# A change to a kernel

A Trainium2 kernel in raw Bass. Each change is traced through the code before it is run; then its result is given, and at the end why.

## The inputs

From the reference program:

~~~python
kernel_name = 'mk_conv_seq_d2_conv_nhwc384_r4_8acd6d'
~~~

The reference program's inputs, by name, type and shape:

~~~text
x: float32 [16, 16, 16, 96]
L0_conv_n1_g: float32 [96]
L0_conv_n1_b: float32 [96]
L0_conv_w_in: float32 [96, 192]
L0_conv_b_in: float32 [192]
L0_conv_k_conv: float32 [3, 3, 1, 192]
L0_conv_on_g: float32 [192]
L0_conv_on_b: float32 [192]
L0_conv_w_out: float32 [192, 96]
L0_conv_b_out: float32 [96]
L0_conv_n2_g: float32 [96]
L0_conv_n2_b: float32 [96]
L0_conv_w1: float32 [96, 384]
L0_conv_b1: float32 [384]
L0_conv_w2: float32 [384, 96]
L0_conv_b2: float32 [96]
L1_conv_norm1_scale: float32 [96]
L1_conv_norm1_bias: float32 [96]
L1_conv_Wu: float32 [96, 96]
L1_conv_bu: float32 [96]
L1_conv_Wg: float32 [96, 96]
L1_conv_bg: float32 [96]
L1_conv_A: float32 [96, 96]
L1_conv_norm2_scale: float32 [96]
L1_conv_norm2_bias: float32 [96]
L1_conv_mlp_w1: float32 [96, 384]
L1_conv_mlp_b1: float32 [384]
L1_conv_mlp_w2: float32 [384, 96]
L1_conv_mlp_b2: float32 [96]
~~~

## The kernel

This version passes the check below. Parts that the changes do not touch are left out, as marked.

~~~python
from contextlib import ExitStack
import concourse.bass as bass
from concourse import mybir
F32 = mybir.dt.float32
F32R = mybir.dt.float32r
ALU = mybir.AluOpType
ACT = mybir.ActivationFunctionType
IMAGES, SIDE, D = 16, 16, 96
INNER, HIDDEN, STEPS = 2 * D, 4 * D, 8
DECAY, GAIN = 0.6, 0.4
P = 128
TOKENS = SIDE * SIDE
TILES = IMAGES // 2
TILE = 2 * TOKENS
CHUNKS = TILE // P
HB = INNER - P
HJ = HIDDEN // P
ROW = SIDE + 2
IMG = (SIDE + 1) * ROW
BANK = 512
AT_A = BANK - IMG
AT_B = ROW + 2
TAPS = [(dy, dx) for dy in (-1, 0, 1) for dx in (-1, 0, 1)]
EPS0, EPS1 = 1e-5, 1e-6
QS = 2 * STEPS - 1
SEEDS = 2 * (STEPS - 1)
T_BANK = 0
# ... lines 28 to 45 stand in the diff
W0_EARLY = 576
W1 = {"Wu": (0, 96), "Wg": (96, 192), "A": (192, 288), "m1": (288, 672), "m2": (672, 960)}
def tile_known(t):
    return not isinstance(t, int) or 0 <= t < TILES
def peeled(i, k):
    return isinstance(i, int) and i == k
def is_last(t):
    return peeled(t, TILES - 1)
def wait(engine, sem, count):
    if not isinstance(count, int) or count > 0:
        engine.wait_ge(sem, count)
def build(nc, x, cols_d, rows_d, w0_d, w1_d, mix_d, ident_d, out):
    x_d = x.rearrange("(t i p) f -> t p i f", i=2, p=P)
    out_d = out.rearrange("(t i p) f -> t p i f", i=2, p=P)
    with ExitStack() as ctx:
        def sb(name, cols, dt=F32, rows=P):
            return ctx.enter_context(nc.sbuf_tensor(name, [rows, cols], dt))
# ... lines 63 to 70 stand in the diff
        w0 = sb("w0", 1248)
        w1 = sb("w1", 960)
        mix = sb("mix", 2 * TOKENS)
        ident = sb("ident", P)
# ... lines 75 to 81 stand in the diff
            ("wi_l", 384), ("w1_l", 384), ("m1_l", 384), ("w3_l", 288)))
        woA_f, woB_f = sb("woA_f", D), sb("woB_f", D)
# ... lines 84 to 90 stand in the diff
        def col(name, n=P):
            k = COLS.index(name)
            return cols[0:n, k:k + 1]
        x_all = sb("x_all", TILES * CHUNKS * D)
        st1, var1, rs1 = sb("st1", 12), sb("var1", 4), sb("rs1", 4)
        st2, var2, rs2, ng2 = sb("st2", 12), sb("var2", 4), sb("rs2", 4), sb("ng2", 4)
# ... lines 97 to 100 left out
        xn1, xn2, xn3, xn4 = (sb(f"xn{k}", CHUNKS * D) for k in (1, 2, 3, 4))
        xc1, xc2 = (sb(f"xc{k}", TILE) for k in (1, 2))
        xh1, xh2, xh3, xh4 = (sb(f"xh{k}", TILE, F32R) for k in (1, 2, 3, 4))
        xl1, xl2, xl3, xl4 = (sb(f"xl{k}", TILE, F32R) for k in (1, 2, 3, 4))
# ... lines 105 to 109 left out
        xb, x2 = sb("xb", CHUNKS * D), sb("x2", CHUNKS * D)
        hid = sb("hid", HJ * TILE)
        th, nu, vh, q = ([sb(f"{n}{k}", TILE) for k in range(2)] for n in ("th", "nu", "vh", "q"))
        h8 = sb("h8", TILE)
        x4, x4b, y = sb("x4", CHUNKS * D), sb("x4b", CHUNKS * D), sb("y", CHUNKS * D)
# ... lines 115 to 121 stand in the diff
            "bn2_step", "var2_ready", "ln2_step", "xn2_ready", "x2b_ready", "tr2_done", "x2_split", "x2_lo",
# ... lines 123 to 134 left out
        def run(engine, body0, body1, turn, head=lambda i: None):
# ... lines 136 to 151 left out
        def w_out_bank(t):
# ... lines 153 to 162 stand in the diff
        def image(p, at):
            return p[:, at:at + SIDE * ROW].rearrange("c (r w) -> c r w", w=ROW)[:, :, 0:SIDE]
        @block.sync
        def _(sp):
            sp.dma_start(x_tile(0).rearrange("p (i f) -> p i f", i=2), x_d[0]).then_inc(s["x_loaded"], 16)
            sp.dma_start(w0[:, 0:W0_EARLY], w0_d[:, 0:W0_EARLY]).then_inc(s["w0_loaded"], 16)
# ... lines 169 to 184 left out
        def _(pool):
# ... lines 186 to 194 stand in the diff
                pool.tensor_tensor(rs[:, :], var[:, :], power[:, :], ALU.pow).then_inc(step, 1)
            def minus_mean(ng, st, step):
                pool.tensor_tensor(ng[:, :], st[:, 1:12:3], minus[:, :], ALU.mult).then_inc(step, 1)
            def normalize(xn, v, ng, rs, ready):
                for k in range(CHUNKS):
                    pool.tensor_scalar(xn[:, k * D:(k + 1) * D], v[:, k * D:(k + 1) * D], ng[:, k:k + 1],
                                       rs[:, k:k + 1], ALU.add, ALU.mult).then_inc(ready, 1)
            def add_row(res, v, row, ready):
# ... lines 203 to 219 stand in the diff
                    split_low(xl2, xc2, xh2).then_inc(s["x2_lo"], 1)
                if tile_known(g):
                    add_row(x_tile(g), x2[:, :], rows[:, D:2 * D], s["x2b_ready"])
                if tile_known(n):
                    pool.wait_ge(s["var1_ready"], n + 1)
                    wait(pool, s["xn1_ready"], 4 * n)
# ... lines 226 to 236 left out
                if tile_known(m):
                    normalize(xn2, x2, ng2, rs2, s["xn2_ready"])
# ... lines 239 to 245 stand in the diff
                if tile_known(n):
# ... lines 247 to 269 left out
        def _(act):
            act.dma_start(cols[:, :], cols_d).then_inc(s["cols_loaded"], 16)
            act.dma_start(ident[:, :], ident_d).then_inc(s["ident_loaded"], 16)
            act.dma_start(rows[:, :], rows_d.broadcast_to([P, 3 * D])).then_inc(s["rows_loaded"], 16)
# ... lines 274 to 298 stand in the diff
                if 0 in parts:
                    wait(act, s["w2_done"], g)
                for j in parts:
                    act.wait_ge(s["hid_psum"], 3 * g + j + 1)
                    act.activation(hid[:, j * TILE:(j + 1) * TILE], bank[banks[j]][:, :], ACT.Gelu,
                                   bias=B[f"b1_{j}"]).then_inc(s["gelu_done"], 1)
# ... lines 305 to 310 left out
            def normalize1(n):
# ... lines 312 to 315 left out
                wait(act, s["trx_done"], n)
                xt = x_tile(n)
# ... lines 318 to 327 stand in the diff
                       .then_inc(s["tap0_done"], 1)
            def body0(i):
                n, f, m, g = i + 2, i + 1, i - 1, i - 2
                if tile_known(m):
                    for k in range(2):
# ... lines 333 to 335 left out
                        act.activation(local[:, k * 384:(k + 1) * 384], bank[4 + k][:, 0:384],
                                       ACT.Copy).then_inc(s["local_ready"], 1)
                if peeled(i, TILES):
                    split3(0)
                if tile_known(f):
# ... lines 341 to 349 stand in the diff
                    wait(act, s["hid_psum"], 3 * g)
                    split_high(xc2[0:D, :], xh2[0:D, :], ln2_bank(g)[0:D, :], s["x2_split"])
                if tile_known(m):
                    wait(act, s["mtr_done"], m)
                    wait(act, s["varm_ready"], m)
                    for a in range(2):
                        act.wait_ge(s["mix_done"], 2 * m + a + 1)
                        act.activation(mixed[:, a * 384:(a + 1) * 384], bank[4 + a][:, 0:384],
                                       ACT.Copy).then_inc(s["mixed_ready"], 1)
                if tile_known(m):
                    act.wait_ge(s["mtr_done"], m + 1)
                    wait(act, s["wout_done"], m)
                    act.activation(mcA[:, :], bank[4][:, :], ACT.Copy).then_inc(s["mc_ready"], 1)
# ... lines 363 to 369 stand in the diff
                    evac_ugv(0)
# ... lines 371 to 374 left out
                    gelu0(g, (6, 7, 6), (0, 1))
# ... lines 376 to 382 stand in the diff
                act.wait_ge(s["ugv_psum"], 3 * c + 1)
                wait(act, s["seeded"], SEEDS * (c - 1))
                act.activation(vh[c % 2][0:D, :], bank[v_bank][0:D, :], ACT.Identity,
                               bias=B["v_half"][0:D]).then_inc(s["ugv_ready"], 1)
# ... lines 387 to 411 left out
            def body1(i):
# ... lines 413 to 432 left out
                if tile_known(m):
# ... lines 434 to 436 left out
                    act.activation(xh4[0:D, :], bank[T_BANK][0:D, :], ACT.Copy).then_inc(s["x4_split"], 1)
# ... lines 438 to 440 left out
        @block.vector
# ... lines 442 to 533 stand in the diff
                dve.tensor_tensor(x_tile(e), psum[:, 0:384], x_tile(e), ALU.add).then_inc(s["x3_ready"], 1)
            def normalize(xn, v, st, rs, ready):
                for k in range(CHUNKS):
                    dve.tensor_scalar(xn[:, k * D:(k + 1) * D], v[:, k * D:(k + 1) * D],
                                      st[:, 3 * k + 1:3 * k + 2], rs[:, k:k + 1],
                                      ALU.subtract, ALU.mult).then_inc(ready, 1)
# ... lines 540 to 567 left out
            def body0(i):
                n, c, m, e = i + 2, i, i - 1, i - 3
                def tap(k, groups=(0, 1)):
                    if not tile_known(c):
                        return
                    for grp in groups:
                        acc, src = tap_views(c, k)[grp]
                        if k == 1:
                            dve.wait_ge(s["tap0_done"], 2 * c + 1 + grp)
                        else:
# ... lines 578 to 584 stand in the diff
                    wait(dve, s["ln1_step"], n)
                    stats(st1, var1, pairs(x_tile(n)), D, EPS0, s["bn1_step"], s["var1_ready"], n,
# ... lines 587 to 602 stand in the diff
                    if tile_known(m):
# ... lines 604 to 613 left out
                if tile_known(m):
                    dve.wait_ge(s["bnm_step"], 2 * m + 2)
                    dve.tensor_scalar(varm[:, :], stm[:, 2:12:3], 1.0 / INNER, EPS0, ALU.mult, ALU.add)\
                       .then_inc(s["varm_ready"], 1)
# ... lines 618 to 624 stand in the diff
                    wait(dve, s["xn2_ready"], 4 * m)
                    wait(dve, s["x2b_ready"], m)
                    dve.wait_ge(s["wout_done"], m + 1)
                    for k in range(CHUNKS):
                        at = 2 * (k % 2) + k // 2
                        dve.scalar_tensor_tensor(out=x2[:, k * D:(k + 1) * D], in0=w_out_bank(m)[:, k * D:(k + 1) * D],
                                                 scalar=rsm[:, at:at + 1], in1=xb[:, k * D:(k + 1) * D],
# ... lines 632 to 641 stand in the diff
                        dve.wait_ge(s["step_done"], SEEDS * c + 2 * k + h + 1)
# ... lines 643 to 709 left out
        def _(pe):
            def wc0(name, lo=0, hi=None, n=P):
                a, b = W0[name]
                return w0[0:n, a + lo:b if hi is None else a + hi]
# ... lines 714 to 759 stand in the diff
                pe.matmul(dst, wh, xh, start=first, stop=False)
                pe.matmul(dst, wh, xl, start=False, stop=False)
# ... lines 762 to 786 left out
            def ugv(f, k):
# ... lines 788 to 793 stand in the diff
                w = slice((2, 1, 0)[k] * D, ((2, 1, 0)[k] + 1) * D)
                three_passes(bank[vgu_bank(f)[k]][0:D, :], w3_h[0:D, w], w3_l[0:D, w],
# ... lines 796 to 813 left out
            def rec_step(c, k):
                if tile_known(c):
                    for h in range(2):
                        pe.wait_ge(s["seeded"], SEEDS * c + 2 * k + h + 1)
# ... lines 818 to 847 stand in the diff
                    wait(pe, s["mc_ready"], 2 * m)
                    for grp, parts in enumerate((((0, cA[m % 2], 0), (2, cA[m % 2], 2 * P + SIDE)),
                                                 ((1, cB[m % 2], 0),))):
                        pe.wait_ge(s["conv_step"], 16 * m + 15 + grp)
                        for k in range(2):
                            for part, acc, at in parts:
                                last = pe.transpose(bank[4 + k][:, part * P:(part + 1) * P],
# ... lines 855 to 871 stand in the diff
# ... lines 872 to 876 left out
                if tile_known(m):
# ... lines 878 to 880 left out
                    for a in range(2):
                        for k in range(2):
                            last = pe.matmul(bank[4 + a][:, 0:384],
# ... lines 884 to 897 stand in the diff
                    for im in range(2):
                        for a in range(2):
                            src = mixed[:, a * 384 + 2 * P * im:a * 384 + 2 * P * im + P]
# ... lines 901 to 909 left out
                if mlp1_now:
                    wait(pe, s["x3_ready"], g)
# ... lines 912 to 917 stand in the diff
                        pe.matmul(w_out_bank(m)[:, k * D:(k + 1) * D], mcA[:, k * P:(k + 1) * P], woA[:, :],
                                  start=True, stop=False)
                        last = pe.matmul(w_out_bank(m)[:, k * D:(k + 1) * D], mcB[:, a * P:(a + 1) * P],
                                         (woB0, woB1)[im][:, :], start=False, stop=True)
                    last.then_inc(s["wout_done"], 1)
                if peeled(i, TILES):
                    set_bits()
                if mlp1_now:
# ... lines 926 to 932 stand in the diff
                mlp2(last - 1, 0, bank[7])
# ... lines 934 to 1022 left out
def kernel(**inputs):
# ... lines 1024 to 1030 left out
    def put_inner(name, v):
        put(name.replace("?", "A"), v[:P])
# ... lines 1033 to 1039 stand in the diff
    for t in range(9):
# ... lines 1041 to 1044 left out
    rows = np.concatenate([a["L0_conv_b_out"], a["L0_conv_b2"], a["L1_conv_mlp_b2"]])[None, :]
    w0 = np.zeros((P, 1248), np.float32)
# ... lines 1047 to 1052 stand in the diff
    w0[:, 960:1248] = a["L0_conv_w2"].reshape(HJ, P, D).transpose(1, 0, 2).reshape(P, HJ * D)
    w1 = np.zeros((P, 960), np.float32)
# ... lines 1055 to 1059 left out
    at = np.arange(SIDE)
# ... lines 1061 to 1072 left out
~~~

## The check

Each version is built for the chip and then run in the instruction-level simulator with its race detector on. The run must end, and the outputs must be finite and agree with the reference within bounds. A version can fail by a data race, a semaphore race, a deadlock, NaN or inf, wrong values, a read of memory that it has not written, or a refusal by the build. The simulator fills memory that was never written with NaN and refuses most reads of bytes that still belong to an earlier tile.

## Change 1, to the kernel above

~~~diff
--- before.py
+++ after.py
@@ -28,18 +28,11 @@
 V_BANK = 6
 M1_BANK = (V_BANK, 7, 1)
 REC_BANK = (4, 2, 5, 3)
-PREP_LHS = 6
-PREP_WIN = 11
-PREP_WOUT = 15
-PREP_BIAS0 = 18
-PREP_BROW = 19
-PREP_WOC = 22
-PREP_W1 = 25
-PREP_WUT = 28
-PREP_BU = 29
-PREP_BG = 30
-PREP_ALL = PREP_BG + HJ
-COLS = (["n1_g", "n1_b", "b_inA", "b_inB"] + [f"kA{t}" for t in range(9)] + [f"kB{t}" for t in range(9)]
+P_BANKS = 5
+WO_COPIES = 5
+L1_COPIES = 9
+L1_HIGH = 7
+COLS = (["n1_g", "n1_b"] + [f"kA{t}" for t in range(9)] + [f"kB{t}" for t in range(9)]
         + ["on_gA", "on_gB", "on_bA", "on_bB", "n2_g", "n2_b", "b1_0", "b1_1", "b1_2",
            "s3", "c3", "bu", "bg", "s4", "c4", "m1_0", "m1_1", "m1_2"])
 W0 = {"w_in": (0, 384), "w_outA": (384, 480), "w_outB": (480, 576), "w1": (576, 960), "w2": (960, 1248)}
@@ -63,8 +56,10 @@
         def sem(name):
             return ctx.enter_context(nc.semaphore(name))
         pA = ctx.enter_context(nc.psum_tensor("pA", [P, 2 * BANK], F32))
-        bank = {b: ctx.enter_context(nc.psum_tensor(f"bank{b}", [P, 512], F32)) for b in (0, 1, 4, 5, 6, 7)}
+        pM = ctx.enter_context(nc.psum_tensor("pM", [P, 2 * BANK], F32))
+        bank = {b: ctx.enter_context(nc.psum_tensor(f"bank{b}", [P, 512], F32)) for b in (0, 1, 4, 5)}
         bank[2], bank[3] = pA[:, 0:BANK], pA[:, BANK:2 * BANK]
+        bank[6], bank[7] = pM[:, 0:BANK], pM[:, BANK:2 * BANK]
         pB = bank[1]
         cols = sb("cols", len(COLS))
         rows = sb("rows", 3 * D)
@@ -75,7 +70,7 @@
         ones = sb("ones", P)
         onbA, onbB = sb("onbA", P), sb("onbB", P)
         w1_f, m1_f, w3_f = sb("w1_f", 384), sb("m1_f", 384), sb("w3_f", 288)
-        lhs_w, lhs_bA, lhs_bB = sb("lhs_w", D + 1), sb("lhs_bA", D + 1), sb("lhs_bB", D + 1)
+        lhs_w = sb("lhs_w", D + 1)
         wi_h, w1_h, m1_h, w3_h = (sb(n, c, F32R) for n, c in (
             ("wi_h", 384), ("w1_h", 384), ("m1_h", 384), ("w3_h", 288)))
         wi_l, w1_l, m1_l, w3_l = (sb(n, c, F32R) for n, c in (
@@ -84,7 +79,7 @@
         woA, woB0, woB1 = sb("woA", D), sb("woB0", D), sb("woB1", D)
         a_i, a_half, wuT, wuai = sb("a_i", D), sb("a_half", D), sb("wuT", D), sb("wuai", D)
         bias = sb("bias", 16)
-        brow = sb("brow", D)
+        brow, brow_p, wo_mean = sb("brow", D), sb("brow_p", D), sb("wo_mean", D)
         B = {n: bias[:, k:k + 1] for k, n in enumerate(
             ["b1_0", "b1_1", "b1_2", "m1_0", "m1_1", "m1_2", "u", "g", "u_neg_half", "g_half",
              "v_half"])}
@@ -115,7 +110,9 @@
         hid1 = sb("hid1", HJ * TILE)
         s = {n: sem(n) for n in (
             "cols_loaded", "ident_loaded", "rows_loaded", "w0_loaded", "w0_rest_loaded", "mix_loaded",
-            "w1_loaded", "ones_set", "pads_zero", "prep", "prep_psum", "prep_high", "prep_low",
+            "w1_loaded", "ones_set", "pads_zero", "x_rows_set", "p_zero", "lhs_ready", "lhs_psum", "wi_ready",
+            "onb_ready", "wo_psum", "wo_copied", "wo_ready", "brow_ready", "w1_high", "w1_low",
+            "a_i_ready", "l1_psum", "l1_copied", "prep_high", "prep_low",
             "x_loaded", "bn1_step", "var1_ready", "ln1_step", "xn1_ready", "trx_done", "x1_split", "x1_lo",
             "p_psum", "tap0_done", "conv_step", "cT_done", "local_ready", "mix_done", "mixed_ready",
             "bnm_step", "varm_ready", "lnm_step", "mtr_done", "mc_ready", "wout_done", "xb_ready", "x2_ready",
@@ -153,10 +150,16 @@
             return bank[1 if t >= TILES - 1 else 0]
         def vgu_bank(t):
             return (2, 3, T_BANK) if peeled(t, 0) else M1_BANK
+        def scan_order(v):
+            return v[0:D, :].rearrange("c (i p a) -> c i a p", i=2, a=2)
+        def scan_psum():
+            return bank[0][0:D, :].rearrange("c (i a p) -> c i a p", i=2, a=2)
+        def p_home(c):
+            return pM if c == 1 else pA
         def tap_views(c, k):
             dy, dx = TAPS[k]
             atA, atB = AT_A + dy * ROW + dx, AT_B + dy * ROW + dx
-            shifted = (pA[:, atA:atA + (2 * SIDE + 1) * ROW], pB[:, atB:atB + SIDE * ROW])
+            shifted = (p_home(c)[:, atA:atA + (2 * SIDE + 1) * ROW], pB[:, atB:atB + SIDE * ROW])
             return [(acc[c % 2][:, :].rearrange("c (r w) -> c r w", w=SIDE),
                      src.rearrange("c (r w) -> c r w", w=ROW)[:, :, 0:SIDE])
                     for acc, src in zip((cA, cB), shifted)]
@@ -186,9 +189,20 @@
             pool.memset(ones[:, :], 1.0).then_inc(s["ones_set"], 1)
             for constant, value in ((power, -0.5), (minus, -1.0)):
                 pool.memset(constant[:, :], value).then_inc(s["ones_set"], 1)
-            for zeroed in (woB0, woB1, lhs_bA, lhs_bB):
+            for zeroed in (woB0, woB1):
                 pool.memset(zeroed[:, :], 0.0).then_inc(s["pads_zero"], 1)
             pool.wait_ge(s["ones_set"], 3)
+            pool.wait_ge(s["pads_zero"], 2)
+            pool.memset(lhs_w[D:D + 1, 0:D], 0.0).then_inc(s["pads_zero"], 1)
+            pool.wait_ge(s["pads_zero"], 3)
+            pool.memset(lhs_w[D:D + 1, D:D + 1], 1.0).then_inc(s["pads_zero"], 1)
+            pool.wait_ge(s["pads_zero"], 4)
+            ones_row = ones[D:D + 1, :].unsqueeze(1).broadcast_to([1, CHUNKS, P])
+            for k, (row, op) in enumerate(((xh1, ALU.mult), (xl1, ALU.subtract))):
+                wait(pool, s["x_rows_set"], k)
+                pool.tensor_tensor(row[D:D + 1, :].rearrange("p (k c) -> p k c", c=P), ones_row, ones_row, op)\
+                    .then_inc(s["x_rows_set"], 1)
+            pool.wait_ge(s["x_rows_set"], 2)
             def split_low(lo, v, hi):
                 return pool.tensor_tensor(lo[0:D, :], v[0:D, :], hi[0:D, :].bitcast(F32), ALU.subtract)
             def inverse_std(rs, var, step):
@@ -203,17 +217,41 @@
                 pool.tensor_tensor(res.rearrange("p (k c) -> p k c", c=D),
                                    v.rearrange("p (k c) -> p k c", c=D),
                                    row.unsqueeze(1).broadcast_to([P, CHUNKS, D]), ALU.add).then_inc(ready, 1)
+            def setup_a_i():
+                pool.wait_ge(s["w1_loaded"], 16)
+                pool.wait_ge(s["ident_loaded"], 16)
+                pool.tensor_tensor(a_i[0:D, :], w1[0:D, W1["A"][0]:W1["A"][1]], ident[0:D, 0:D], ALU.subtract)\
+                    .then_inc(s["a_i_ready"], 1)
+            def setup_w1_low():
+                pool.wait_ge(s["w1_high"], 2)
+                pool.tensor_tensor(w1_l[0:D, :], w1_f[0:D, :], w1_h[0:D, :].bitcast(F32), ALU.subtract)\
+                    .then_inc(s["w1_low"], 1)
+            def setup_w_out():
+                pool.wait_ge(s["wo_copied"], WO_COPIES)
+                pool.wait_ge(s["rows_loaded"], 16)
+                pool.tensor_tensor(brow[:, :], brow_p[:, :], rows[:, 0:D], ALU.add).then_inc(s["brow_ready"], 1)
+                pool.wait_ge(s["onb_ready"], 4)
+                pool.wait_ge(s["pads_zero"], 4)
+                for k, (res, v, lo, hi) in enumerate(((woA, woA_f, 0, P), (woB0, woB_f, 0, HB),
+                                                      (woB1, woB_f, HB, P))):
+                    wait(pool, s["wo_ready"], k)
+                    pool.tensor_tensor(res[lo:hi, :], v[lo:hi, :], wo_mean[lo:hi, :], ALU.add)\
+                        .then_inc(s["wo_ready"], 1)
+                pool.wait_ge(s["wo_ready"], 3)
             def setup2():
-                for count, low, v, high in ((8, w3_l, w3_f, w3_h), (9, m1_l, m1_f, m1_h)):
+                for count, low, v, high in ((6, w3_l, w3_f, w3_h), (7, m1_l, m1_f, m1_h)):
                     pool.wait_ge(s["prep_high"], count)
                     pool.tensor_tensor(low[0:D, :], v[0:D, :], high[0:D, :].bitcast(F32), ALU.subtract)\
                         .then_inc(s["prep_low"], 1)
             def body0(i):
                 n, f, c, m, g = i + 2, i + 1, i, i - 1, i - 2
-                if tile_known(f):
+                if tile_known(f) and not peeled(f, 0):
                     pool.wait_ge(s["x1_split"], 2 * f + 2)
                     wait(pool, s["p_psum"], 2 * f)
                     split_low(xl1, xc1, xh1).then_inc(s["x1_lo"], 1)
+                if peeled(i, 0):
+                    setup_a_i()
+                    setup_w1_low()
                 if tile_known(g):
                     pool.wait_ge(s["x2_split"], 2 * g + 2)
                     wait(pool, s["hid_psum"], 3 * g)
@@ -239,7 +277,8 @@
                 if tile_known(c):
                     pool.wait_ge(s["x_loaded"], 16 * c + 16)
                     if peeled(i, 0):
-                        pool.wait_ge(s["prep"], PREP_BROW)
+                        setup_w_out()
+                        pool.wait_ge(s["brow_ready"], 1)
                     wait(pool, s["x2_ready"], 4 * c)
                     add_row(xb[:, :], x_tile(c), brow[:, :], s["xb_ready"])
             def ln3_std(n):
@@ -274,25 +313,59 @@
             def split_high(xc, xh, src, done):
                 act.activation(xc, src, ACT.Copy).then_inc(done, 1)
                 act.activation(xh, src, ACT.Copy).then_inc(done, 1)
+            def w0s(name, n=P):
+                return w0[0:n, W0[name][0]:W0[name][1]]
+            def setup_on():
+                act.wait_ge(s["cols_loaded"], 16)
+                act.wait_ge(s["ones_set"], 1)
+                for res, name in ((onbA, "on_bA"), (onbB, "on_bB")):
+                    act.activation(res[:, :], ones[:, :], ACT.Copy, scale=col(name)).then_inc(s["onb_ready"], 1)
+                act.wait_ge(s["w0_loaded"], 16)
+                for res, w, name in ((woA_f, "w_outA", "on_gA"), (woB_f, "w_outB", "on_gB")):
+                    act.activation(res[:, :], w0s(w), ACT.Copy, scale=col(name)).then_inc(s["onb_ready"], 1)
+            def setup_w1():
+                act.wait_ge(s["w0_rest_loaded"], 16)
+                act.activation(w1_f[0:D, :], w0s("w1", D), ACT.Copy, scale=col("n2_g", D)).then_inc(s["w1_high"], 1)
+                act.wait_ge(s["w1_high"], 1)
+                act.activation(w1_h[0:D, :], w1_f[0:D, :], ACT.Copy).then_inc(s["w1_high"], 1)
+            def setup_w_out():
+                act.wait_ge(s["wo_psum"], 1)
+                act.activation(brow_p[:, :], bank[4][:, P:P + D], ACT.Copy).then_inc(s["wo_copied"], 1)
+                act.activation(wo_mean[:, :], bank[4][:, 2 * P:2 * P + D], ACT.Copy, scale=-1.0 / INNER)\
+                   .then_inc(s["wo_copied"], 1)
+                for j in range(HJ):
+                    act.activation(B[f"b1_{j}"], bank[4][:, j:j + 1], ACT.Identity, bias=col(f"b1_{j}"))\
+                       .then_inc(s["wo_copied"], 1)
+            def setup1():
+                act.wait_ge(s["w1_loaded"], 16)
+                act.activation(a_half[0:D, :], w1[0:D, W1["A"][0]:W1["A"][1]], ACT.Copy, scale=0.5)\
+                   .then_inc(s["l1_copied"], 1)
+                act.wait_ge(s["l1_psum"], 1)
+                act.activation(wuT[0:D, :], bank[5][0:D, 0:D], ACT.Copy).then_inc(s["l1_copied"], 1)
+                for k, name in enumerate(("u", "g")):
+                    act.activation(B[name][0:D], bank[5][0:D, P + k:P + k + 1], ACT.Identity, bias=col(f"b{name}", D))\
+                       .then_inc(s["l1_copied"], 1)
+                for j in range(HJ):
+                    act.activation(B[f"m1_{j}"], bank[5][:, P + 2 + j:P + 3 + j], ACT.Identity, bias=col(f"m1_{j}"))\
+                       .then_inc(s["l1_copied"], 1)
+            def setup_v():
+                act.wait_ge(s["l1_psum"], 2)
+                act.activation(B["v_half"][0:D], bank[5][0:D, 2 * P + D:2 * P + D + 1], ACT.Copy, scale=0.5)\
+                   .then_inc(s["l1_copied"], 1)
+                act.activation(wuai[0:D, :], bank[5][0:D, 2 * P:2 * P + D], ACT.Copy, scale=0.5)\
+                   .then_inc(s["l1_copied"], 1)
             def setup2():
-                act.wait_ge(s["prep"], PREP_BG)
+                act.wait_ge(s["l1_copied"], L1_COPIES)
                 for name, source, scale in (("u_neg_half", "u", -0.5), ("g_half", "g", 0.5)):
                     act.activation(B[name][0:D], B[source][0:D], ACT.Copy, scale=scale)\
                        .then_inc(s["prep_high"], 1)
-                act.wait_ge(s["w1_loaded"], 16)
-                act.wait_ge(s["prep_psum"], 7)
-                act.activation(B["v_half"][0:D], bank[7][0:D, 2 * P:2 * P + 1], ACT.Copy, scale=0.5)\
-                   .then_inc(s["prep_high"], 1)
                 act.activation(w3_f[0:D, 0:2 * D], w1[0:D, 0:2 * D], ACT.Copy, scale=col("s3", D))\
-                   .then_inc(s["prep_high"], 1)
-                act.activation(wuai[0:D, :], bank[7][0:D, P:P + D], ACT.Copy, scale=0.5)\
                    .then_inc(s["prep_high"], 1)
                 act.activation(m1_f[0:D, :], w1[0:D, W1["m1"][0]:W1["m1"][1]], ACT.Copy, scale=col("s4", D))\
                    .then_inc(s["prep_high"], 1)
-                act.wait_ge(s["prep_high"], 5)
                 act.activation(w3_f[0:D, 2 * D:3 * D], wuai[0:D, :], ACT.Copy, scale=col("s3", D))\
                    .then_inc(s["prep_high"], 1)
-                act.wait_ge(s["prep_high"], 7)
+                act.wait_ge(s["prep_high"], 5)
                 act.activation(w3_h[0:D, :], w3_f[0:D, :], ACT.Copy).then_inc(s["prep_high"], 1)
                 act.activation(m1_h[0:D, :], m1_f[0:D, :], ACT.Copy).then_inc(s["prep_high"], 1)
             def gelu0(g, banks, parts=range(HJ)):
@@ -318,10 +391,11 @@
                 for k in range(CHUNKS):
                     act.activation(xn1[:, k * D:(k + 1) * D], xt[:, k * D:(k + 1) * D], ACT.Copy,
                                    scale=rs1[:, k:k + 1]).then_inc(s["xn1_ready"], 1)
-            def first_taps(f):
+            def first_taps(f, groups=(0, 1)):
                 if not tile_known(f):
                     return
-                for grp, (acc, src) in enumerate(tap_views(f, 0)):
+                for grp in groups:
+                    acc, src = tap_views(f, 0)[grp]
                     act.wait_ge(s["p_psum"], 2 * f + 1 + grp)
                     wait(act, s["cT_done"], 2 * (f - 2) + 1 + grp)
                     act.activation(acc, src, ACT.Copy, scale=col(("kA0", "kB0")[grp]))\
@@ -341,9 +415,10 @@
                     act.wait_ge(s["trx_done"], f + 1)
                     wait(act, s["x1_lo"], f)
                     wait(act, s["p_psum"], 2 * f)
-                    split_high(xc1[0:D, :].rearrange("c (i p a) -> c i a p", i=2, a=2),
-                               xh1[0:D, :].rearrange("c (i p a) -> c i a p", i=2, a=2),
-                               bank[0][0:D, :].rearrange("c (i a p) -> c i a p", i=2, a=2), s["x1_split"])
+                    if peeled(f, 0):
+                        act.activation(scan_order(xh1), scan_psum(), ACT.Copy).then_inc(s["x1_split"], 2)
+                    else:
+                        split_high(scan_order(xc1), scan_order(xh1), scan_psum(), s["x1_split"])
                 if tile_known(g):
                     act.wait_ge(s["tr2_done"], g + 1)
                     wait(act, s["x2_lo"], g)
@@ -363,7 +438,12 @@
                     act.activation(mcB[:, :], bank[5][:, 0:TOKENS], ACT.Copy).then_inc(s["mc_ready"], 1)
                 first_w_in = peeled(i, -1)
                 if first_w_in:
+                    setup_on()
                     first_taps(f)
+                if peeled(i, 0):
+                    setup_w_out()
+                    setup_w1()
+                    setup1()
                 if peeled(i, 1):
                     setup2()
                 if peeled(i, TILES):
@@ -376,7 +456,11 @@
                 normalize1(n)
                 if tile_known(g) and not is_last(g):
                     gelu0(g, (6, 7, 6), (2,))
-                if not first_w_in:
+                if peeled(i, 0):
+                    first_taps(f, [0])
+                    setup_v()
+                    first_taps(f, [1])
+                elif not first_w_in:
                     first_taps(f)
             def evac_ugv(c):
                 v_bank, g_bank, u_bank = vgu_bank(c)
@@ -442,92 +526,31 @@
         def _(dve):
             def pairs(v):
                 return [v[:, 2 * a * D:2 * (a + 1) * D].rearrange("p (j c) -> p c j", j=2) for a in range(2)]
-            def stats(st, var, sources, width, eps, step, ready, t, between):
+            def stats(st, var, sources, width, eps, step, ready, t, between=lambda a: None):
                 for a, v in enumerate(sources):
                     dve.bn_stats(st[:, 6 * a:6 * a + 6], v).then_inc(step, 1)
                 between(0)
                 dve.wait_ge(step, 2 * t + 2)
                 between(1)
                 dve.tensor_scalar(var[:, :], st[:, 2:12:3], 1.0 / width, eps, ALU.mult, ALU.add).then_inc(ready, 1)
-            count = [0]
-            def prep(instruction):
-                count[0] += 1
-                instruction.then_inc(s["prep"], 1)
-                return count[0]
-            def split_weight(v, hi, lo, width, done):
-                dve.wait_ge(s["prep"], done)
-                high = prep(dve.tensor_copy(hi[0:D, 0:width], v[0:D, 0:width]))
-                dve.wait_ge(s["prep"], high)
-                return prep(dve.tensor_tensor(lo[0:D, 0:width], v[0:D, 0:width],
-                                              hi[0:D, 0:width].bitcast(F32), ALU.subtract))
-            def w0s(name, n=P):
-                return w0[0:n, W0[name][0]:W0[name][1]]
-            def w1s(name, n=P):
-                return w1[0:n, W1[name][0]:W1[name][1]]
-            def scaled(res, v, factor):
-                return prep(dve.tensor_scalar(res, v, factor, None, ALU.mult, ALU.bypass))
-            def setup_w_in():
+            def setup_p():
+                for p in (bank[2], bank[3], pB, bank[6], bank[7]):
+                    dve.memset(p[:, :], 0.0).then_inc(s["p_zero"], 1)
+            def setup_lhs():
                 dve.wait_ge(s["cols_loaded"], 16)
                 dve.wait_ge(s["ident_loaded"], 16)
-                dve.wait_ge(s["pads_zero"], 4)
-                prep(dve.tensor_scalar(lhs_w[0:D, 0:D], ident[0:D, 0:D], -1.0 / D, col("n1_g", D),
-                                       ALU.add, ALU.mult))
-                prep(dve.tensor_copy(lhs_w[0:D, D:D + 1], col("n1_b", D)))
-                prep(dve.tensor_copy(lhs_bA[:, D:D + 1], col("b_inA")))
-                done = prep(dve.tensor_copy(lhs_bB[:, D:D + 1], col("b_inB")))
-                dve.wait_ge(s["ones_set"], 1)
-                ones_row = ones[D:D + 1, :].unsqueeze(1).broadcast_to([1, CHUNKS, P])
-                for row, value in ((xh1, 1.0), (xl1, 0.0)):
-                    done = prep(dve.tensor_scalar(row[D:D + 1, :].rearrange("p (k c) -> p k c", c=P), ones_row,
-                                                  value, None, ALU.mult, ALU.bypass))
-                assert done == PREP_LHS
-                dve.wait_ge(s["prep_psum"], 1)
-                for p in (bank[2], bank[3], pB):
-                    prep(dve.memset(p[:, :], 0.0))
-                high = prep(dve.tensor_copy(wi_h[0:D + 1, :], bank[5][0:D + 1, 0:384]))
-                dve.wait_ge(s["prep"], high)
-                done = prep(dve.tensor_tensor(wi_l[0:D + 1, :], bank[5][0:D + 1, 0:384],
-                                              wi_h[0:D + 1, :].bitcast(F32), ALU.subtract))
-                assert done == PREP_WIN
-            def setup0():
-                dve.wait_ge(s["ones_set"], 1)
-                scaled(onbA[:, :], ones[:, :], col("on_bA"))
-                scaled(onbB[:, :], ones[:, :], col("on_bB"))
-                scaled(woA_f[:, :], w0s("w_outA"), col("on_gA"))
-                done = scaled(woB_f[:, :], w0s("w_outB"), col("on_gB"))
-                assert done == PREP_WOUT
-                dve.wait_ge(s["prep_psum"], 2)
-                for k, name in enumerate(("b1_0", "b1_1", "b1_2")):
-                    done = prep(dve.tensor_tensor(B[name], bank[4][:, k:k + 1], col(name), ALU.add))
-                assert done == PREP_BIAS0
-                dve.wait_ge(s["prep_psum"], 3)
-                dve.wait_ge(s["rows_loaded"], 16)
-                done = prep(dve.tensor_tensor(brow[:, :], bank[5][:, 0:D], rows[:, 0:D], ALU.add))
-                assert done == PREP_BROW
-                dve.wait_ge(s["prep_psum"], 4)
-                for res, v, lo, hi in ((woA, woA_f, 0, P), (woB0, woB_f, 0, HB), (woB1, woB_f, HB, P)):
-                    done = prep(dve.scalar_tensor_tensor(out=res[lo:hi, :], in0=bank[6][lo:hi, 0:D],
-                                                         scalar=-1.0 / INNER, in1=v[lo:hi, :],
-                                                         op0=ALU.mult, op1=ALU.add))
-                assert done == PREP_WOC
-                done = scaled(w1_f[0:D, :], w0s("w1", D), col("n2_g", D))
-                done = split_weight(w1_f, w1_h, w1_l, 384, done)
-                assert done == PREP_W1
-            def setup1():
-                dve.wait_ge(s["w1_loaded"], 16)
-                prep(dve.tensor_tensor(a_i[0:D, :], w1s("A", D), ident[0:D, 0:D], ALU.subtract))
-                done = scaled(a_half[0:D, :], w1s("A", D), 0.5)
-                dve.wait_ge(s["prep_psum"], 5)
-                done = prep(dve.tensor_copy(wuT[0:D, :], bank[7][0:D, 0:D]))
-                assert done == PREP_WUT
-                dve.wait_ge(s["prep_psum"], 6)
-                bu = prep(dve.tensor_tensor(B["u"][0:D], bank[6][0:D, 0:1], col("bu", D), ALU.add))
-                assert bu == PREP_BU
-                prep(dve.tensor_tensor(B["g"][0:D], bank[6][0:D, 1:2], col("bg", D), ALU.add))
-                for j in range(HJ):
-                    done = prep(dve.tensor_tensor(B[f"m1_{j}"], bank[6][:, 2 + j:3 + j], col(f"m1_{j}"),
-                                                  ALU.add))
-                assert done == PREP_ALL
+                dve.tensor_scalar(lhs_w[0:D, 0:D], ident[0:D, 0:D], -1.0 / D, col("n1_g", D),
+                                  ALU.add, ALU.mult).then_inc(s["lhs_ready"], 1)
+                dve.tensor_copy(lhs_w[0:D, D:D + 1], col("n1_b", D)).then_inc(s["lhs_ready"], 1)
+            def setup_w_in():
+                dve.wait_ge(s["lhs_psum"], 1)
+                dve.tensor_copy(wi_h[0:D + 1, :], bank[5][0:D + 1, 0:384]).then_inc(s["wi_ready"], 1)
+                dve.wait_ge(s["wi_ready"], 1)
+                dve.tensor_tensor(wi_l[0:D + 1, :], bank[5][0:D + 1, 0:384],
+                                  wi_h[0:D + 1, :].bitcast(F32), ALU.subtract).then_inc(s["wi_ready"], 1)
+                dve.wait_ge(s["x1_split"], 2)
+                dve.tensor_tensor(scan_order(xl1), scan_psum(), scan_order(xh1).bitcast(F32), ALU.subtract)\
+                   .then_inc(s["x1_lo"], 1)
             def residual3(e, psum):
                 dve.wait_ge(s["x2b_ready"], e + 1)
                 dve.wait_ge(s["w2_done"], e + 1)
@@ -578,7 +601,10 @@
                             dve.wait_ge(s["conv_step"], 16 * c + 2 * k - 3 + grp)
                         dve.scalar_tensor_tensor(out=acc, in0=src, scalar=col(f"k{'AB'[grp]}{k}"), in1=acc,
                                                  op0=ALU.mult, op1=ALU.add).then_inc(s["conv_step"], 1)
+                if peeled(i, -2):
+                    setup_p()
                 if peeled(i, -1):
+                    setup_lhs()
                     setup_w_in()
                 if tile_known(n):
                     dve.wait_ge(s["x_loaded"], 16 * n + 16)
@@ -587,16 +613,12 @@
                           between=lambda grp: tap(1, [grp]))
                 else:
                     tap(1)
-                if peeled(i, -1):
-                    setup0()
                 tap(2)
                 tap(3)
                 if tile_known(e):
                     residual3(e, bank[7])
                 if peeled(i, TILES):
                     ln3_low(0)
-                if peeled(i, 1):
-                    setup1()
                 tap(4)
                 tap(5)
                 def mixed_stats(a):
@@ -618,7 +640,7 @@
                 tap(7, [1])
                 if peeled(i, TILES):
                     ln3_normalize(1)
-                tap(8, [0])
+                tap(8)
                 if tile_known(m):
                     dve.wait_ge(s["xb_ready"], m + 1)
                     dve.wait_ge(s["lnm_step"], m + 1)
@@ -632,10 +654,7 @@
                                                  op0=ALU.mult, op1=ALU.add).then_inc(s["x2_ready"], 1)
                     wait(dve, s["ln2_step"], 2 * m)
                     dve.wait_ge(s["x2_ready"], 4 * m + 4)
-                    stats(st2, var2, pairs(x2), D, EPS0, s["bn2_step"], s["var2_ready"], m,
-                          between=lambda grp: tap(8, [1]) if grp == 0 else None)
-                else:
-                    tap(8, [1])
+                    stats(st2, var2, pairs(x2), D, EPS0, s["bn2_step"], s["var2_ready"], m)
             def step(c, k, halves=(0, 1)):
                 if tile_known(c):
                     for h in halves:
@@ -714,46 +733,43 @@
             def wc1(name, lo=0, hi=None, n=P):
                 a, b = W1[name]
                 return w1[0:n, a + lo:b if hi is None else a + hi]
-            def setup_bias():
-                pe.wait_ge(s["cols_loaded"], 16)
+            def setup_w_in():
                 pe.wait_ge(s["w0_loaded"], 16)
-                pe.wait_ge(s["prep"], PREP_LHS)
-                pe.matmul(bank[5][0:D + 1, 0:384], lhs_w[0:D, :], wc0("w_in", n=D), start=True, stop=True)
-                pe.matmul(bank[5][0:D + 1, 0:P], lhs_bA[:, :], ident[:, :], start=False, stop=True,
-                          skip_group_check=True)
-                pe.matmul(bank[5][0:D + 1, P:P + HB], lhs_bB[0:HB, :], ident[0:HB, 0:HB], start=False, stop=True,
-                          skip_group_check=True)
-                pe.matmul(bank[5][0:D + 1, 3 * P - HB:3 * P], lhs_bB[0:HB, :], ident[0:HB, 0:HB], start=False,
-                          stop=True, skip_group_check=True).then_inc(s["prep_psum"], 1)
+                pe.wait_ge(s["pads_zero"], 4)
+                pe.wait_ge(s["lhs_ready"], 2)
+                pe.matmul(bank[5][0:D + 1, 0:384], lhs_w[0:D + 1, :], wc0("w_in", n=D + 1), start=True, stop=True)\
+                  .then_inc(s["lhs_psum"], 1)
+            def setup_w_out():
                 pe.wait_ge(s["w0_rest_loaded"], 16)
+                pe.wait_ge(s["onb_ready"], 4)
                 for j in range(HJ):
-                    last = pe.matmul(bank[4][:, j:j + 1], wc0("w1", j * P, (j + 1) * P, D), col("n2_b", D),
-                                     start=True, stop=True)
-                last.then_inc(s["prep_psum"], 1)
-            def setup_w_out():
-                pe.wait_ge(s["prep"], PREP_WOUT)
-                pe.matmul(bank[5][:, 0:D], onbA[:, :], wc0("w_outA"), start=True, stop=False)
-                pe.matmul(bank[5][:, 0:D], onbB[0:HB, :], wc0("w_outB", n=HB), start=False, stop=True)\
-                  .then_inc(s["prep_psum"], 1)
-                pe.matmul(bank[6][:, 0:D], ones[:, :], woA_f[:, :], start=True, stop=False)
-                pe.matmul(bank[6][:, 0:D], ones[0:HB, :], woB_f[0:HB, :], start=False, stop=True)\
-                  .then_inc(s["prep_psum"], 1)
+                    pe.matmul(bank[4][:, j:j + 1], wc0("w1", j * P, (j + 1) * P, D), col("n2_b", D),
+                              start=True, stop=True)
+                pe.matmul(bank[4][:, P:P + D], onbA[:, :], wc0("w_outA"), start=True, stop=False)
+                pe.matmul(bank[4][:, P:P + D], onbB[0:HB, :], wc0("w_outB", n=HB), start=False, stop=True)
+                pe.matmul(bank[4][:, 2 * P:2 * P + D], ones[:, :], woA_f[:, :], start=True, stop=False)
+                pe.matmul(bank[4][:, 2 * P:2 * P + D], ones[0:HB, :], woB_f[0:HB, :], start=False, stop=True)\
+                  .then_inc(s["wo_psum"], 1)
             def setup1():
                 pe.wait_ge(s["w1_loaded"], 16)
-                pe.transpose(bank[7][0:D, 0:D], wc1("Wu", n=D), ident[0:D, 0:D]).then_inc(s["prep_psum"], 1)
-                pe.matmul(bank[6][0:D, 0:1], wc1("Wu", n=D), col("c3", D), start=True, stop=True)
-                pe.matmul(bank[6][0:D, 1:2], wc1("Wg", n=D), col("c3", D), start=True, stop=True)
+                pe.wait_ge(s["wi_ready"], 2)
+                pe.transpose(bank[5][0:D, 0:D], wc1("Wu", n=D), ident[0:D, 0:D])
+                pe.matmul(bank[5][0:D, P:P + 1], wc1("Wu", n=D), col("c3", D), start=True, stop=True)
+                pe.matmul(bank[5][0:D, P + 1:P + 2], wc1("Wg", n=D), col("c3", D), start=True, stop=True)
                 for j in range(HJ):
-                    last = pe.matmul(bank[6][:, 2 + j:3 + j], wc1("m1", j * P, (j + 1) * P, D), col("c4", D),
-                                     start=True, stop=True)
-                last.then_inc(s["prep_psum"], 1)
+                    last = pe.matmul(bank[5][:, P + 2 + j:P + 3 + j], wc1("m1", j * P, (j + 1) * P, D),
+                                     col("c4", D), start=True, stop=True)
+                last.then_inc(s["l1_psum"], 1)
             def setup2():
-                pe.wait_ge(s["prep"], PREP_BU)
-                pe.matmul(bank[7][0:D, P:P + D], wuT[0:D, :], a_i[0:D, :], start=True, stop=True)
-                pe.matmul(bank[7][0:D, 2 * P:2 * P + 1], a_i[0:D, :], B["u"][0:D], start=True, stop=True)\
-                  .then_inc(s["prep_psum"], 1)
-            def transposes(dst, src, done):
+                pe.wait_ge(s["a_i_ready"], 1)
+                pe.wait_ge(s["l1_copied"], L1_COPIES - 2)
+                pe.matmul(bank[5][0:D, 2 * P:2 * P + D], wuT[0:D, :], a_i[0:D, :], start=True, stop=True)
+                pe.matmul(bank[5][0:D, 2 * P + D:2 * P + D + 1], a_i[0:D, :], B["u"][0:D], start=True, stop=True)\
+                  .then_inc(s["l1_psum"], 1)
+            def transposes(dst, src, done, by_chunk=None):
                 for k in range(CHUNKS):
+                    if by_chunk is not None:
+                        pe.wait_ge(by_chunk, k + 1)
                     last = pe.transpose(dst[0:D, k * P:(k + 1) * P], src[:, k * D:(k + 1) * D], ident[:, :])
                 last.then_inc(done, 1)
             def three_passes(dst, wh, wl, xh, xl, first=True, last=True):
@@ -788,6 +804,8 @@
                 if k == 0:
                     pe.wait_ge(s["x3_lo"], f + 1)
                     if peeled(f, 0):
+                        pe.wait_ge(s["prep_high"], L1_HIGH)
+                        pe.wait_ge(s["prep_low"], 2)
                         pe.wait_ge(s["conv_step"], 16 * TILES)
                     else:
                         wait(pe, s["y_ready"], f - 2)
@@ -818,30 +836,41 @@
                         pe.wait_ge(s["q_ready"], QS * c + max(2 * k + h, 1))
                         pe.matmul(rec(k, h), a_half[0:D, :], q[c % 2][0:D, half(h)], start=False, stop=True,
                                   skip_group_check=True).then_inc(s["step_done"], 1)
-            def w_in(f):
-                pe.wait_ge(s["x1_lo"], f + 1)
-                pe.wait_ge(s["x1_split"], 2 * f + 2)
-                if f == 0:
-                    pe.wait_ge(s["prep"], PREP_WIN)
-                wait(pe, s["conv_step"], 16 * f - 1)
-                passes = ((wi_h, xh1), (wi_h, xl1), (wi_l, xh1))
-                for w, x_ in passes:
+            passes = ((wi_h, xh1), (wi_l, xh1), (wi_h, xl1))
+            def w_in_wait(f, n):
+                if n == 0:
+                    pe.wait_ge(s["x1_split"], 2 * f + 2)
+                    if f == 0:
+                        pe.wait_ge(s["wi_ready"], 2)
+                        pe.wait_ge(s["x_rows_set"], 2)
+                        pe.wait_ge(s["p_zero"], P_BANKS)
+                if n == 2:
+                    pe.wait_ge(s["x1_lo"], f + 1)
+            def w_in_a(f):
+                if f == 2:
+                    pe.wait_ge(s["conv_step"], 15)
+                elif f > 2:
+                    pe.wait_ge(s["conv_step"], 16 * f - 1)
+                for n, (w, x_) in enumerate(passes):
+                    w_in_wait(f, n)
                     for im in range(2):
-                        last = pe.matmul(image(pA, AT_A + im * IMG), w[0:D + 1, 0:P],
+                        last = pe.matmul(image(p_home(f), AT_A + im * IMG), w[0:D + 1, 0:P],
                                          x_[0:D + 1, im * TOKENS:(im + 1) * TOKENS],
-                                         start=w is wi_h and x_ is xh1, stop=w is wi_l)
+                                         start=n == 0, stop=n == 2)
                 last.then_inc(s["p_psum"], 1)
+            def w_in_b(f):
                 wait(pe, s["conv_step"], 16 * f)
                 for im in range(2):
-                    for w, x_ in passes:
+                    for n, (w, x_) in enumerate(passes):
                         last = pe.matmul(image(pB, AT_B), w[0:D + 1, P * (im + 1):P * (im + 2)],
                                          x_[0:D + 1, im * TOKENS:(im + 1) * TOKENS],
-                                         start=im == 0 and w is wi_h and x_ is xh1, stop=im == 1 and w is wi_l)
+                                         start=im == 0 and n == 0, stop=im == 1 and n == 2)
                 last.then_inc(s["p_psum"], 1)
             def body0(i):
                 f, m, g, e = i + 1, i - 1, i - 2, i - 3
                 if peeled(i, 1):
-                    pe.wait_ge(s["prep"], PREP_WOC)
+                    pe.wait_ge(s["wo_copied"], WO_COPIES)
+                    pe.wait_ge(s["l1_copied"], L1_COPIES)
                 if tile_known(e):
                     mlp2(e, 0, bank[7])
                 if tile_known(m):
@@ -855,17 +884,20 @@
                                                     acc[:, at + k * P:at + (k + 1) * P], ident[:, :])
                         last.then_inc(s["cT_done"], 1)
                 if peeled(i, -1):
-                    setup_bias()
+                    setup_w_in()
+                if peeled(i, 0):
+                    setup_w_out()
                 if tile_known(f):
-                    pe.wait_ge(s["xn1_ready"], 4 * f + 4)
+                    if not peeled(f, 0):
+                        pe.wait_ge(s["xn1_ready"], 4 * f + 4)
+                    if peeled(f, 1):
+                        pe.wait_ge(s["x1_lo"], 1)
                     wait(pe, s["x1_split"], 2 * f)
                     wait(pe, s["x2_ready"], 4 * m)
                     if peeled(i, -1):
                         pe.wait_ge(s["ident_loaded"], 16)
-                    transposes(bank[0], xn1, s["trx_done"])
-                if peeled(i, -1):
-                    setup_w_out()
-                if peeled(i, 1):
+                    transposes(bank[0], xn1, s["trx_done"], s["xn1_ready"] if peeled(f, 0) else None)
+                if peeled(i, 0):
                     setup1()
                 if tile_known(e):
                     mlp2(e, 1, bank[7])
@@ -884,14 +916,12 @@
                                              mix[:, k * TOKENS + a * P:k * TOKENS + (a + 1) * P],
                                              local[:, k * 384:(k + 1) * 384], start=(k == 0), stop=(k == 1))
                         last.then_inc(s["mix_done"], 1)
-                if peeled(i, 1):
-                    setup2()
                 mlp1_now = tile_known(g) and not is_last(g)
                 if mlp1_now:
-                    if peeled(i, 2):
-                        pe.wait_ge(s["prep"], PREP_ALL)
-                        pe.wait_ge(s["prep_high"], 9)
-                        pe.wait_ge(s["prep_low"], 2)
+                    if peeled(g, 0):
+                        pe.wait_ge(s["w1_high"], 2)
+                        pe.wait_ge(s["w1_low"], 1)
+                        pe.wait_ge(s["conv_step"], 31)
                     mlp1(g, 0, bank[6])
                 if tile_known(m):
                     pe.wait_ge(s["mixed_ready"], 2 * m + 2)
@@ -912,6 +942,8 @@
                     mlp1(g, 1, bank[7])
                 if tile_known(m):
                     pe.wait_ge(s["mc_ready"], 2 * m + 2)
+                    if peeled(m, 0):
+                        pe.wait_ge(s["wo_ready"], 3)
                     wait(pe, s["x2_split"], 2 * m)
                     for k in range(CHUNKS):
                         im, a = k // 2, k % 2
@@ -926,7 +958,10 @@
                     pe.wait_ge(s["gelu_done"], 3 * g + 1)
                     mlp1(g, 2, bank[6])
                 if tile_known(f):
-                    w_in(f)
+                    w_in_a(f)
+                    if peeled(i, 0):
+                        setup2()
+                    w_in_b(f)
             def turn():
                 last = TILES - 1
                 rec_step(0, 0)
@@ -1033,7 +1068,6 @@
         put(name.replace("?", "B"), np.concatenate([v[P:], v[P:]]))
     for name, source in VECTORS.items():
         put(name, a[source])
-    put_inner("b_in?", a["L0_conv_b_in"])
     put_inner("on_g?", a["L0_conv_on_g"])
     put_inner("on_b?", a["L0_conv_on_b"])
     taps = a["L0_conv_k_conv"].reshape(9, INNER)
@@ -1047,6 +1081,8 @@
     w0[:D, 0:P] = a["L0_conv_w_in"][:, :P]
     w0[:D, P:P + HB] = a["L0_conv_w_in"][:, P:]
     w0[:D, 2 * P + HB:3 * P] = a["L0_conv_w_in"][:, P:]
+    w0[D, 0:P + HB] = a["L0_conv_b_in"]
+    w0[D, 2 * P + HB:3 * P] = a["L0_conv_b_in"][P:]
     w0[:, 384:480] = a["L0_conv_w_out"][:P]
     w0[:, 480:576] = np.concatenate([a["L0_conv_w_out"][P:]] * 2)
     w0[:D, 576:960] = a["L0_conv_w1"]
~~~

### Trace

1. Hunks in order.
 - Constants: `PREP_*` are replaced by `P_BANKS`=5, `WO_COPIES`=5, `L1_COPIES`=9, `L1_HIGH`=7; the `b_in` columns go.
 - PSUM: `pM` (two banks) replaces separate banks 6 and 7.
 - SBUF: `lhs_bA/lhs_bB` go, `brow_p`, `wo_mean` come.
 - Semaphores: `prep`, `prep_psum` are split into about fifteen names.
 - Helpers `scan_order`, `scan_psum`, `p_home`: tile 1 convolves from `pM`.
 - Pool: `lhs_w` row 96, rows 96 of `xh1`/`xl1`, `a_i`, `w1_l`, `brow`, `woA/woB0/woB1`.
 - ACT: `setup_on`, `setup_w1`, `setup_w_out`, `setup1`, `setup_v`, shortened `setup2`, split `first_taps`, one copy for tile 0's split.
 - DVE: `setup_p`, `setup_lhs`, `setup_w_in`; tap 8 is moved.
 - PE: setup moves to banks 4 and 5, pass order changes, `w_in` splits in two.
 - Host: `b_in` goes into row 96 of `w0`.

2. Space. PSUM: `pA` and `pM` take 2 banks each, plus 0, 1, 4, 5, which is eight. SBUF: 2×97 columns leave, 2×96 come, a slight shrink.

3. Folded bias. `lhs_w[96,0:96]`=0 and `lhs_w[96,96]`=1 come from Pool, with `pads_zero` reaching 4. DVE writes partitions 0..95 and counts `lhs_ready` 2. PE waits `w0_loaded` 16, `pads_zero` 4, `lhs_ready` 2. Output row 96 is n1_b·w_in + b_in. The host fills columns 0..191 and 320..383 of row 96, the same column ranges the deleted matmuls added to. Other `w0` uses in those columns: none printed. Values agree.

4. Rows 96. `ones*ones`=1 goes to `xh1`, `ones-ones`=0 to `xl1`, both ordered after `ones_set` 3. All later writers take `0:D`. PE waits `x_rows_set` 2 at f=0, so the rows are written before the first read.

5. Start-up, i=-2 and -1. DVE runs `setup_p` (5 memsets), then tile 0's statistics. Pool makes the inverse deviation and ACT normalizes. PE runs `setup_w_in`, then transposes by chunk on `xn1_ready` 1..4. ACT copies bank 0 to `xh1`, `x1_split`=2. DVE waits `lhs_psum` 1, writes `wi_h`, `wi_l` (`wi_ready` 2), waits `x1_split` 2, writes `xl1`, `x1_lo`=1. PE's first two passes need `x1_split` 2, `wi_ready` 2, `p_zero` 5, and the third needs `x1_lo` 1. Does anything wait backwards? ACT's `setup_on` waits only DMAs and `ones_set`; `first_taps(0)` waits `p_psum` 1 and 2. No cycle.

6. Is bank 0 overwritten while DVE still reads it? The PE's f=1 transposes wait `x1_split` 2 and `if peeled(f, 1): pe.wait_ge(s["x1_lo"], 1)`. ACT finished its read before DVE started, so there is no two-engine collision. DVE has one PSUM and one SBUF input, within the Trainium skill's PSUM limit of one tensor input from PSUM for VectorE.

7. `.then_inc(s["x1_split"], 2)` on an activation. The quick reference of the Trainium skill says compute semaphores increment by 1. Could a step of 2 be refused or break a count? Every `x1_split` wait is an even total (2f, 2f+2), so the value 2 fits all waits. Whether the builder accepts the step is not shown by a printed line; this stays a residual doubt.

8. `x1_lo` has two incrementers: DVE for tile 0, Pool from f=1. Pool waits `x1_split` 4; ACT produces that only after `x1_lo` 1. The increments are ordered, so no wait can be met by the wrong one.

9. Trip i=0, PE: `setup_w_out` waits `w0_rest_loaded` and `onb_ready` 4 (two `onb`, two `wo_f`), and fills bank 4 at columns 0..2, 128..223, 256..351. Each accumulation group closes before the next `start`, so the whole-bank clearing of written-bits harms none. The removed `cols_loaded` wait is covered through `lhs_ready`; `ones` through `onb_ready`. Transposes of tile 1 follow, then `setup1` in bank 5 after `wi_ready` 2 (DVE's reads done).

10. Trip i=0, ACT: `x1_split` to 4, then `wo_copied` 1+1+3=5, `w1_high` 2, `l1_copied` 1+1+2+3=7, `normalize1(2)`, tap 0 group A on `p_psum` 3, `setup_v` on `l1_psum` 2 giving `l1_copied` 9, group B on `p_psum` 4. PE: `w_in_a(1)` needs `x1_lo` 2; `setup2` needs `a_i_ready` 1 and `l1_copied` 7; `w_in_b(1)` needs `conv_step` 16, tile 0's taps on DVE. Pool: split low of tile 1, `a_i`, `w1_l` on `w1_high` 2, tile 2's deviation, then `wo_copied` 5. Does ACT's `normalize1(2)` need Pool while Pool needs ACT? Pool needs `w1_high`, issued earlier on ACT. The chain closes without a cycle.

11. Bank 5 in `setup2`: the 7 of `L1_COPIES - 2` includes every ACT read of the first contents. At i=1 PE waits `wo_copied` 5 and `l1_copied` 9 before conv transposes reuse banks 4 and 5. Closed by those two waits.

12. `pM`. PE writes banks 6, 7 for f=1 only after `p_zero` 5. Image 0 occupies columns 206..493, image 1 512..799; tap reads span 187 to 818, all zeroed or written. f=2 returns to `pA` and waits `conv_step` 15, tile 0's group A finished. f=3 waits 47, tile 2's group A finished. Could `mlp1(0)` at i=2 overwrite banks 6 and 7 early? It waits 31 = 16+15, tile 1's last group A tap. `c == 1` and `f > 2` on a loop value: `cA[m % 2]` and `t >= TILES - 1` are already evaluated on tile numbers in the same body, so these are ordinary integers.

13. Tap 8: `7[1]` is increment 14, `8[0]` 15, `8[1]` 16; the waits are 13 and 14. Only issue position changes. `between` gets a default, so x2's `stats` call is complete.

14. Weights. Pool adds `wo_mean` (scaled by -1/INNER) to `woA_f` and to both halves of `woB_f` after `onb_ready` 4 and `wo_copied` 5; PE waits `wo_ready` 3 at m=0. `brow` precedes `xb` by `brow_ready` 1. `w1_h/w1_l` are covered at g=0 by `w1_high` 2 and `w1_low` 1. `b1_*` reach gelu through `hid_psum`, since PE had waited `wo_copied` 5.

15. `setup2` on ACT after `l1_copied` 9: `prep_high` 2, then 3, 4, 5, wait 5, then 6 and 7. Pool's waits 6 and 7 match `w3_h` and `m1_h`. PE's first `ugv` waits 7 and `prep_low` 2. `wuai` and `v_half` are within the 9.

16. Overwrites of `xh1`: ACT at f=1 waits `p_psum` 2 and `x1_lo` 1; Pool's `xl1` waits `p_psum` 2. Both old readers are finished.

17. Forecast. No uncovered access or cycle came out of the printed lines. The riskiest new access is tile 1's image in banks 6 and 7 against `mlp1(0)`, closed by `pe.wait_ge(s["conv_step"], 31)`. The remaining doubt is the compute increment of 2, with a build refusal as its consequence. A pass is expected.

Verdict before the run: it passes the check (chance of passing: 82 in 100).

### Result

The version passed the check.

## Why change 1 passed

A near version failed with a data race:

~~~text
RaceCondition: Serialization hazard (Pool instruction with Q7 core 4 reading SBUF partitions 64-79 then Pool instruction with Q7 core 0 reading SBUF partitions 64-79): the earlier instruction is Pool instruction #22 and engine Pool is only synchronized with Pool instructions through #16 when the current instruction issues; two Q7 cores both reading, or both writing, the same 16 SBUF partitions at the same time can corrupt data and hang the Pool engine (seen on trn2 hardware). Make the Pool engine wait for the earlier instruction's completion before it issues the current one.
Earlier instruction:
[cut]
~~~

From that version to this one:

~~~diff
--- before.py
+++ after.py
@@ -233,7 +233,10 @@
                 pool.wait_ge(s["onb_ready"], 4)
                 pool.wait_ge(s["pads_zero"], 4)
-                for res, v, lo, hi in ((woA, woA_f, 0, P), (woB0, woB_f, 0, HB), (woB1, woB_f, HB, P)):
+                for k, (res, v, lo, hi) in enumerate(((woA, woA_f, 0, P), (woB0, woB_f, 0, HB),
+                                                      (woB1, woB_f, HB, P))):
+                    wait(pool, s["wo_ready"], k)
                     pool.tensor_tensor(res[lo:hi, :], v[lo:hi, :], wo_mean[lo:hi, :], ALU.add)\
                         .then_inc(s["wo_ready"], 1)
+                pool.wait_ge(s["wo_ready"], 3)
             def setup2():
                 for count, low, v, high in ((6, w3_l, w3_f, w3_h), (7, m1_l, m1_f, m1_h)):
~~~

The version could most easily have broken in Pool's `setup_w_out`. `woB1` is built from `woB_f[64:128]` and `wo_mean[64:128]` (HB = 64), so its operands start at partition 64 and Q7 core 0 serves partitions 64-79. The `brow` add and `woA` start at partition 0, where core 4 serves 64-79.

`wait(pool, s["wo_ready"], k)` makes `woB1` wait for 2, that is, for `woA` and `woB0`. The closing `pool.wait_ge(s["wo_ready"], 3)` keeps the following `add_row(xb[:, :], ...)`, again from partition 0, behind `woB1`.

The near version lacked both lines. Its message has core 4 of #22, then core 0, reading partitions 64-79, with Pool synchronized only through #16. The later instruction is likely the `woB1` add; the earlier is likely `woA` or the `brow` add, since `woB0` covers only partitions 0-63.

The deciding rule, two Q7 cores on the same 16 partitions, comes from the message. The Trainium skill supports it only in part: consecutive Pool instructions are no barrier between cores. The row-96 instructions have their own waits, `pads_zero` 2, 3, 4 and `x_rows_set` 1, 2. Before the change, DVE's `scalar_tensor_tensor` made these three sums and Pool only zeroed `woB0` and `woB1`, so no Q7 core took part in the sums.

The trace in hindsight. The forecast was right. Its reasons miss one real risk: step 14 checks who fills `woB_f` and `wo_mean` and that PE waits `wo_ready` 3, but not the Pool waits between the three adds, nor the shift of Q7 cores at start partition 64. Step 4 likewise passes over the core shift of the row-96 writes.

Recounted: 206..493, 512..799, 31, 47, and the totals 5, 7 and 9 agree with the code. In step 12, 187..818 is the range of the slices; the views keep 16 of each row's 18 columns, so the reads themselves end at 816, which does not change the conclusion.



The result settles step 7's doubt for the checker: the increment of 2 on `x1_split` builds and runs. Step 7 rested on unknown builder behaviour; no chip run was shown.

To carry over. When elementwise work moves to Pool and operands start at different partitions, map each instruction's Q7 cores from its start partition, and check for a completion wait both before and after the shifted instruction.
